# A change to a kernel

A Trainium2 kernel in raw Bass. Each change is traced through the code before it is run; then its result is given, and at the end why.

## The inputs

From the reference program:

~~~python
kernel_name = 'mk_seq_preln_d2_jaxref_r8_5e3e24'
~~~

The reference program's inputs, by name, type and shape:

~~~text
L0_attn_x: float32 [4, 1024, 128]
L0_attn_in_proj_w: bfloat16 [512, 128]
L0_attn_out_proj_w: bfloat16 [128, 256]
L0_attn_conv_w: bfloat16 [256, 1, 4]
L0_attn_conv_b: bfloat16 [256]
L0_attn_dt_proj_w: bfloat16 [256, 64]
L0_attn_dt_proj_b: bfloat16 [256]
L0_attn_x_proj_w: bfloat16 [96, 256]
L0_attn_A_log: bfloat16 [256, 16]
L0_attn_D_skip: bfloat16 [256]
L0_ffn_wg: float32 [128, 8]
L0_ffn_w1: float32 [8, 128, 512]
L0_ffn_w2: float32 [8, 512, 128]
L1_attn_sin: float32 [512, 8]
L1_attn_cos: float32 [512, 8]
L1_attn_decay: float32 [16, 2, 1]
L1_attn_Wq: float32 [128, 128]
L1_attn_Wv: float32 [128, 128]
L1_attn_Wo: float32 [128, 128]
L1_attn_Wg: float32 [128, 128]
L1_attn_ln_g: float32 [128]
L1_attn_ln_b: float32 [128]
L1_ffn_weight: float32 [128, 128]
L1_ffn_aux_weight1: float32 [128, 128]
L1_ffn_aux_weight2: float32 [128, 128]
L1_ffn_bias: float32 [128]
~~~

## The kernel

This version passes the check below. Parts that the changes do not touch are left out, as marked.

~~~python
import concourse.bass as bass
from concourse import mybir
from contextlib import ExitStack
class Stage:
    def __init__(self, sem, per):
        self.sem, self.per = sem, per
    def at(self, b, k):
        return b * self.per + (k + 1)
def mamba_moe_retention(nc: bass.Bass, x, w_bf, w_dt, vec_bf, w_f, vec_f, ffn_bias, w1, w2, out):
    fp32 = mybir.dt.float32
    bf16 = mybir.dt.bfloat16
    i32 = mybir.dt.int32
    ALU = mybir.AluOpType
    ACT = mybir.ActivationFunctionType
    AX = mybir.AxisListType
    P = 128
    B, L, M = x.shape
    T = L // P
    C = 512
    H = L // C
    TC = C // P
    ND = 2
    N = 16
    TAPS = 4
    PAD = TAPS - 1
    R = w_dt.shape[0]
    E, _, F = w1.shape
    NF = F // P
    CAP = B * L // E
    S = H * N
    EPS = 1e-5
    FAR = 65536.0
    x_v = x.rearrange("b (t p) m -> b p t m", p=P)
    out_v = out.rearrange("b (h t p) m -> b h p t m", p=P, h=H)
    slot_x = nc.dram_tensor("slot_x", (E * CAP, M), fp32, kind="Internal").ap()
    b_rows_d = nc.dram_tensor("b_rows_d", (N, L), bf16, kind="Internal").ap()
    slot_y = nc.dram_tensor("slot_y", (E * CAP, M), fp32, kind="Internal").ap()
    ctx = ExitStack()
    with ctx:
        def sb(name, shape, dt=fp32):
            return ctx.enter_context(nc.sbuf_tensor(name, shape, dt))
        def sem(name):
            return ctx.enter_context(nc.semaphore(name))
        stages = {}
        def stage(engine, name, per):
            s = Stage(sem(name), per)
            stages.setdefault(engine, []).append(s)
            return s
# ... lines 49 to 83 left out
        X = sb("X", [P, T, M])
# ... lines 85 to 97 left out
        u_n = sb("u_n", [P, ND, L], bf16)
        dtr = sb("dtr", [R, L], bf16)
        bct_n = sb("bct_n", [2 * N, L], bf16)
        sp_l = sb("sp_l", [P, ND, L])
        sp_r = sb("sp_r", [P, ND, L])
        sz = sb("sz", [P, ND, L], bf16)
        bct = sb("bct", [2 * N, L], bf16)
        delta = sb("delta", [P, ND, L], bf16)
        dtu = sb("dtu", [P, ND, L])
        b_rows = sb("b_rows", [P, N, L], bf16)
        AHEAD = 4
        dbu = sb("dbu", [P, AHEAD, ND, C])
        hs = sb("hs", [P, 2, ND, C])
        hc = sb("hc", [P, 2, ND, C])
        carry = sb("carry", [P, N, ND])
        yg = sb("yg", [P, ND, L], bf16)
        xa = sb("xa", [P, B * T, M])
        slot_all = sb("slot_all", [P, B * T], i32)
        gate_all = sb("gate_all", [P, B * T])
        xn1 = sb("xn1", [P, T, M])
        xn1T = sb("xn1T", [P, L])
        r_mx = sb("r_mx", [P, T])
        r_sh = sb("r_sh", [P, T, E])
        r_ex = sb("r_ex", [P, T, E])
        r_sm = sb("r_sm", [P, T])
# ... lines 123 to 140 left out
        xn2T = xn1T
        state = dbu[:, 0, :, :]
        ret = dbu[:, 1, :, :]
        sgate = hs[:, 0, :, :]
        retn = hs[:, 1, :, :]
        retT = hc[:, 0, :, :]
        y4 = hc[:, 1, :, :]
        x3 = dtu[:, :, :].rearrange("p d (t m) -> p (d t) m", m=M)
        xn2 = xn1
# ... lines 150 to 157 left out
        bank = [ctx.enter_context(nc.psum_tensor(f"bank{i}", [P, C], fp32)) for i in range(8)]
# ... lines 159 to 162 left out
        GB = 4
# ... lines 164 to 181 left out
        bctd, deld, dtud, szcp = [stage("dve", n, k) for n, k in (("bctd", H), ("deld", H), ("dtud", H), ("szcp", 1))]
        cb, summed = [stage("pe", n, S) for n in ("cb", "summed")]
        da, carr = stage("act", "da", ND * S), stage("act", "carr", ND * N)
        dbud = stage("pool", "dbud", S)
        scan, hcd = stage("dve", "scan", ND * S), stage("dve", "hcd", S)
        ygd = stage("dve", "ygd", ND * H)
        outp, tr1, lgt, cnt = [stage("pe", n, k) for n, k in
# ... lines 189 to 193 left out
        NR = 19
# ... lines 195 to 207 left out
        N_POOL, N_DVE = 13, 1 + 1 + ND * TAPS + ND + 5
        block = ctx.enter_context(nc.Block())
        def credit(eng, engine):
            for s in stages[engine]:
                eng.sem_inc(s.sem, 1)
        def wait(eng, s, b, k):
            eng.wait_ge(s.sem, s.at(b, k))
        def fence(eng, own):
            eng.sem_inc(own, 1)
        @block.sync
        def _(sp):
# ... lines 219 to 224 left out
            for k in range(2):
                sp.dma_start(ew1[:, k, :], w1[k]).then_inc(w1_in[k], 16)
                sp.dma_start(ew2[:, k, :].rearrange("p (f m) -> p f m", f=NF),
                             w2[k].rearrange("(f p) m -> p f m", p=P)).then_inc(w2_in[k], 16)
            def b_to_all(b, first=False):
                wait(sp, bce, b, H)
                fence(sp, sp_fence)
# ... lines 232 to 238 left out
                for g in range(N // GB):
# ... lines 240 to 242 left out
                    sp.dma_start(b_rows[:, g * GB:(g + 1) * GB, :],
                                 b_rows_d[g * GB:(g + 1) * GB, :].unsqueeze(0).to_broadcast([P, GB, L])).then_inc(b_in[g], 16)
            b_to_all(0, True)
            with sp.Fori(1, B) as b:
# ... lines 247 to 250 left out
            def slots_in(e, k):
                sp.dma_start(ex[:, k, :].rearrange("p (t m) -> p t m", t=TC),
                             slot_x[bass.ds((2 * e + k) * CAP, CAP), :].rearrange("(t p) m -> p t m", p=P)).then_inc(ex_in[k], 16)
# ... lines 254 to 280 left out
        def _(pool):
# ... lines 282 to 303 left out
            def inv_sqrt(vin, vtmp, vout, s_var, k_var, s_eps, s_out, b, k, cols):
                wait(pool, s_var, b, k_var)
                fence(pool, pool_fence)
                pool.tensor_scalar(vtmp, vin, EPS, None, ALU.add).then_inc(s_eps.sem, 1)
                wait(pool, s_eps, b, k + 1)
                pool.tensor_tensor(vout, vtmp, half_neg[:, 0:cols], ALU.pow).then_inc(s_out.sem, 1)
            def before(b, s):
                if s == 3:
                    inv_sqrt(mv[:, :, 1], ve[:, :], rstd[:, :], aggr, T, eps1, rs1, b, 0, T)
            SCATTER = 22
            def after(b, s):
                if s == 8:
                    inv_sqrt(mv1[:, :, 1], ve1[:, :], rstd1[:, :], aggr1, T, eps2, rs2, b, 0, T)
                if SCATTER <= s < SCATTER + T:
                    if s == SCATTER:
                        wait(pool, route, b, NR)
                        fence(pool, pool_fence)
                        pool.wait_ge(slots_zeroed, 16)
                    t = s - SCATTER
                    pool.indirect_dma_start(slot_x, bass.IndirectOffsetOnAxis(slot[:, t:t + 1], 0), xn1[:, t, :], None,
                                            bounds_check=E * CAP - 1, oob_is_err=False).then_inc(scattered, 16)
                if s == S - 1:
                    pool.wait_ge(scattered, b * (16 * T) + 16 * T)
                    fence(pool, sdone.sem)
            def turn(b, nxt=True, prev=True):
                for s in range(S):
                    h, n = divmod(s, N)
                    if n == 0:
                        wait(pool, dtud, b, h + 1)
                    if h == 0 and n % GB == 0:
                        pool.wait_ge(b_in[n // GB], b * 16 + 16)
                    if s >= AHEAD:
                        wait(pool, scan, b, ND * (s - AHEAD + 1))
                    elif prev:
                        wait(pool, scan, b - 1, ND * (S + s - AHEAD + 1))
                    pool.tensor_tensor(dbu[:, s % AHEAD, :, :], dtu[:, :, h * C:(h + 1) * C],
                                       b_rows[:, n, h * C:(h + 1) * C].unsqueeze(1).to_broadcast([P, ND, C]), ALU.mult).then_inc(dbud.sem, 1)
                    if nxt:
                        before(b + 1, s)
                    if prev:
                        after(b - 1, s)
            for s in range(S):
                before(0, s)
            turn(0, prev=False)
            with pool.Fori(1, B - 1) as b:
                turn(b)
            turn(B - 1, nxt=False)
            for s in range(S):
                after(B - 1, s)
            for k in range(2):
                pool.wait_ge(eo_out[k], 16 * (E // 2))
            def gather(b):
                wait(pool, x2d, b, 0)
                fence(pool, pool_fence)
                pool.memset(g_y[:, :, :], 0.0).then_inc(gprep.sem, 1)
                pool.tensor_copy(slot2[:, :], slot_all[:, bass.ds(b * T, T)]).then_inc(gprep.sem, 1)
                wait(pool, gprep, b, 2)
                fence(pool, pool_fence)
                for t in range(T):
                    pool.indirect_dma_start(g_y[:, t, :], None, slot_y, bass.IndirectOffsetOnAxis(slot2[:, t:t + 1], 0),
                                            bounds_check=E * CAP - 1, oob_is_err=False).then_inc(gathered[t // TC], 16)
            def norms(ln, s_var, s_eps, s_out, b):
                for h in range(H):
                    ts = slice(h * TC, (h + 1) * TC)
                    inv_sqrt(ln[1][:, ts, 1], ln[2][:, ts], ln[3][:, ts], s_var, TC * (h + 1), s_eps, s_out, b, h, TC)
            def results(b):
                wait(pool, sent, b, 0)
                for h in range(H):
                    wait(pool, fftd, b, h + 1)
                    fence(pool, pool_fence)
                    pool.tensor_tensor(res[:, h, :], x3[:, h * TC:(h + 1) * TC, :].rearrange("p t m -> p (t m)"), fft[:, h, :], ALU.add).then_inc(resd.sem, 1)
# ... lines 375 to 391 left out
        def _(act):
# ... lines 393 to 398 left out
            act.dma_start(slot_x.rearrange("(t p) m -> p t m", p=P),
                          zrow[:, :].unsqueeze(1).to_broadcast([P, E * CAP // P, M])).then_inc(slots_zeroed, 16)
            act.wait_ge(c_dve, 2)
            act.preload_act_table_set("natural_log_exp_and_others")
            act.activation(a_exp[:, :], a_log, ACT.Exp).then_inc(c_act, 1)
            def unit(b, j):
                h, m = divmod(j, 4)
                wait(act, inp, b, j + 1)
                src = bank[6 - j % 2][:, :]
                if m < ND:
                    act.activation(xin[:, m, PAD + h * C:PAD + (h + 1) * C], src, ACT.Copy).then_inc(ine.sem, 1)
                else:
                    act.activation(zb[:, m - ND, h * C:(h + 1) * C], src, ACT.Copy).then_inc(ine.sem, 1)
            def soft(b, k, part):
                h, d = divmod(k, ND)
                cs = slice(h * C, (h + 1) * C)
                if part == 0:
                    wait(act, dtp, b, k + 1)
                    act.activation(sp_l[:, d, cs], bank[6 - k % 2][:, :], ACT.Abs, bias=dt_b[:, d:d + 1]).then_inc(spa.sem, 1)
                    act.activation(sp_r[:, d, cs], bank[6 - k % 2][:, :], ACT.Relu, bias=dt_b[:, d:d + 1]).then_inc(spr.sem, 1)
                elif part == 1:
                    wait(act, spa, b, k + 1)
                    act.activation(sp_l[:, d, cs], sp_l[:, d, cs], ACT.Exp, scale=-1.0).then_inc(spe.sem, 1)
                else:
                    wait(act, spe, b, k + 1)
                    act.activation(sp_l[:, d, cs], sp_l[:, d, cs], ACT.Ln, bias=1.0).then_inc(spl.sem, 1)
            def before(b, s, first=False):
                if s == 6:
                    wait(act, xtr, b, 1)
                    wait(act, inp, b, 0)
                    act.activation(xnT[:, :], bank5b, ACT.Copy).then_inc(xte.sem, 1)
                if s in (8, 10, 12, 14):
                    if s == 8:
                        wait(act, conv, b, 0)
                        wait(act, szd, b, 0)
                    unit(b, s - 8)
                    unit(b, s - 7)
                if s == 18:
                    act.preload_act_table_set("silu_and_others")
                    wait(act, ine, b, 4 * H)
                    wait(act, szcp, b, 0)
                    for d in range(ND):
                        act.activation(sz_n[:, d, :], zb[:, d, :], ACT.Silu).then_inc(szd.sem, 1)
                    wait(act, dtud, b, 0)
                    if not first:
                        wait(act, summed, b - 1, N + 1)
                    for k in range(ND * H):
                        h, d = divmod(k, ND)
                        wait(act, conv, b, k + 1)
                        act.activation(u_n[:, d, h * C:(h + 1) * C], bank[6 - k % 2][:, :], ACT.Silu, bias=conv_b[:, d:d + 1]).then_inc(ud.sem, 1)
                    act.preload_act_table_set("natural_log_exp_and_others")
                if s == 21:
                    wait(act, bctd, b, 0)
                    for h in range(H):
                        wait(act, bcp, b, h + 1)
                        act.activation(bct_n[:, h * C:(h + 1) * C], bank[6 - h][0:2 * N, :], ACT.Copy).then_inc(bce.sem, 1)
                if s == 23:
                    for h in range(H):
                        wait(act, dtrp, b, h + 1)
                        act.activation(dtr[:, h * C:(h + 1) * C], bank[6 - h][0:R, :], ACT.Copy).then_inc(dtre.sem, 1)
                if s in (25, 26):
                    if s == 25:
                        wait(act, deld, b, 0)
                    soft(b, s - 25, 0)
                if s in (29, 30):
                    soft(b, s - 27, 0)
                if s in (27, 31):
                    for k in range(ND):
                        soft(b, (s - 27) // 2 + k, 1)
                if s in (28, 31):
                    for k in range(ND):
                        soft(b, (0 if s == 28 else ND) + k, 2)
            def after(b, s):
                if s in (10, 12):
                    h = (s - 10) // 2
                    wait(act, tr1, b, h + 1)
                    act.activation(xn1T[:, h * C:(h + 1) * C], bank[7][:, :], ACT.Copy).then_inc(te1.sem, 1)
                if s == 14:
                    wait(act, route, b, 2)
                    act.activation(r_ex[:, :, :], r_sh[:, :, :], ACT.Exp).then_inc(exd.sem, 1)
            def turn(b, nxt=True, prev=True):
                for s in range(S):
                    h, n = divmod(s, N)
                    if n == 0:
                        wait(act, deld, b, h + 1)
                    for d in range(ND):
                        if s >= 1:
                            wait(act, scan, b, ND * (s - 1) + d + 1)
                        elif prev:
                            wait(act, scan, b - 1, ND * (S - 1) + d + 1)
                        act.activation(bank[2 + d][:, :], delta[:, d, h * C:(h + 1) * C], ACT.Exp,
                                       scale=a_neg[:, d * N + n:d * N + n + 1]).then_inc(da.sem, 1)
                        if 1 <= s <= N:
                            act.activation(carry[:, s - 1, d:d + 1], hs[:, (s - 1) % 2, d, C - 1:C], ACT.Copy).then_inc(carr.sem, 1)
                    if nxt:
                        before(b + 1, s)
                    if prev:
                        after(b - 1, s)
            for s in range(S):
                before(0, s, True)
            act.wait_ge(c_dve, N_DVE)
            turn(0, prev=False)
            with act.Fori(1, B - 1) as b:
                turn(b)
            turn(B - 1, nxt=False)
            for s in range(S):
                after(B - 1, s)
# ... lines 506 to 517 left out
            def mixer_in(b):
                for h in range(H):
                    wait(act, tr2, b, h + 1)
                    act.activation(xn2T[:, h * C:(h + 1) * C], bank[0][:, :], ACT.Copy).then_inc(te2.sem, 1)
                for h in range(H):
                    wait(act, gp, b, h + 1)
                    act.activation(sgate[:, h, :], bank[3][:, :], ACT.Silu).then_inc(sgd.sem, 1)
            def mixer_affine(b):
                for h in range(H):
                    wait(act, trN, b, h + 1)
                    act.activation(retT[:, h, :], bank[6][:, :], ACT.Identity, bias=ln_b, scale=ln_g).then_inc(aff.sem, 1)
            def feed_forward(b):
                for h in range(H):
                    wait(act, tr3, b, h + 1)
                    act.activation(xn3T[:, h, :], bank[0][:, :], ACT.Copy).then_inc(te3.sem, 1)
                    wait(act, ffP, b, h + 1)
                    wait(act, resd, b, 0)
                    act.activation(fft[:, h, :], bank[6][:, :], ACT.Tanh).then_inc(fftd.sem, 1)
# ... lines 536 to 543 left out
        def _(dve):
# ... lines 545 to 550 left out
            for k in range(ND * TAPS):
                dve.tensor_scalar(diag[:, k, :], identb[:, :], conv_w[:, k:k + 1], None, ALU.mult).then_inc(c_dve, 1)
            for d in range(ND):
                dve.tensor_scalar(diag[:, ND * TAPS + d, :], identb[:, :], d_skip[:, d:d + 1], None, ALU.mult).then_inc(c_dve, 1)
            dve.memset(onesf[:, :], 1.0).then_inc(c_dve, 1)
            dve.memset(onesb[:, :], 1.0).then_inc(c_dve, 1)
            dve.memset(xin[:, :, 0:PAD], 0.0).then_inc(c_dve, 1)
            dve.memset(taken[:, :], -1.0).then_inc(c_dve, 1)
            dve.wait_ge(c_act, 1)
            dve.tensor_scalar(a_neg[:, :], a_exp[:, :], -1.0, None, ALU.mult).then_inc(c_dve, 1)
            dve.wait_ge(c_dve, N_DVE)
            def layer_norm(src, stv, mvv, rsv, dst, ks, s_st, s_ag, s_rs, rs_k, s_nr, b, k0):
                n = len(ks)
                for t in ks:
                    dve.bn_stats(stv[:, t, :], src(t)).then_inc(s_st.sem, 1)
                wait(dve, s_st, b, k0 + n)
                fence(dve, dve_fence)
                for t in ks:
                    dve.bn_aggr(mvv[:, t, :], stv[:, t, :]).then_inc(s_ag.sem, 1)
                wait(dve, s_ag, b, k0 + n)
                wait(dve, s_rs, b, rs_k)
                for t in ks:
                    dve.tensor_scalar(dst(t), src(t), mvv[:, t, 0:1], rsv[:, t:t + 1], ALU.subtract, ALU.mult).then_inc(s_nr.sem, 1)
            def over_e(v):
                return v.unsqueeze(2).to_broadcast([P, T, E])
            te = lambda v: v.rearrange("p e t -> p t e")
            flat = lambda v: v.rearrange("p e t -> p (e t)")
# ... lines 578 to 580 left out
            def routing(b, i):
                wait(dve, route, b, i)
                if i == 0:
                    wait(dve, lgt, b, 1)
                    ins = dve.reduce_max(r_mx[:, :], lg, AX.X)
                elif i == 1:
                    ins = dve.tensor_tensor(r_sh[:, :, :], lg, over_e(r_mx[:, :]), ALU.subtract)
                elif i == 2:
                    ins = dve.tensor_scalar(r_pr[:, :, :], r_sh[:, :, :], 0.0, None, ALU.is_ge)
                elif i == 3:
                    ins = dve.tensor_tensor(r_pr[:, :, :], r_pr[:, :, :], prio[:, :, :], ALU.mult)
                elif i == 4:
                    ins = dve.reduce_max(r_pm[:, :], r_pr[:, :, :], AX.X)
                elif i == 5:
                    ins = dve.tensor_tensor(te(mask[:, :, :]), r_pr[:, :, :], over_e(r_pm[:, :]), ALU.is_equal)
                elif i == 6:
                    wait(dve, exd, b, 1)
                    ins = dve.reduce_sum(r_sm[:, :], r_ex[:, :, :], AX.X)
                elif i == 7:
                    fence(dve, dve_fence)
                    ins = dve.reciprocal(gate_all[:, bass.ds(b * T, T)], r_sm[:, :])
                elif i == 8:
                    wait(dve, cnt, b, 1)
                    ins = dve.tensor_tensor_scan(flat(r_in[:, :, :]), keep_run[:, :], tot, 0.0, ALU.mult, ALU.add)
                elif i == 9:
                    ins = dve.tensor_tensor(flat(r_ex2[:, :, :]), flat(r_in[:, :, :]), tot, ALU.subtract)
                elif i == 10:
                    ins = dve.tensor_tensor(loc[:, :, :], r_ex2[:, :, :], cum, ALU.add)
                elif i == 11:
                    ins = dve.tensor_tensor(loc[:, :, :], loc[:, :, :], taken[:, :].unsqueeze(2).to_broadcast([P, E, T]), ALU.add)
                elif i == 12:
                    ins = dve.tensor_tensor(taken[:, :], taken[:, :], r_in[:, :, T - 1], ALU.add)
                elif i == 13:
                    ins = dve.tensor_scalar(pen[:, :, :], loc[:, :, :], float(CAP), FAR, ALU.is_ge, ALU.mult)
                elif i == 14:
                    ins = dve.tensor_tensor(loc[:, :, :], loc[:, :, :], e_base[:, :, :], ALU.add)
                elif i == 15:
                    ins = dve.tensor_tensor(loc[:, :, :], loc[:, :, :], pen[:, :, :], ALU.add)
                elif i == 16:
                    ins = dve.tensor_tensor(loc[:, :, :], loc[:, :, :], mask[:, :, :], ALU.mult)
                elif i == 17:
                    ins = dve.reduce_sum(slot_f[:, :], te(loc[:, :, :]), AX.X)
                else:
                    dve.tensor_scalar(slot_all[:, bass.ds(b * T, T)], slot_f[:, :], 1.0, None, ALU.mult).then_inc(slotd.sem, 1)
                    wait(dve, sdone, b, 0)
                    ins = dve.tensor_copy(slot[:, :], slot_f[:, :])
                ins.then_inc(route.sem, 1)
            def xa_tile(b, t):
                return xa[:, bass.ds(b * T + t, 1), :].rearrange("p t m -> p (t m)")
            def before(b, s, first=False):
                if s == 0:
                    dve.wait_ge(x_in, b * 16 + 16)
                    for t in range(T):
                        dve.bn_stats(st[:, t, :], X[:, t, :]).then_inc(stat.sem, 1)
                if s == 1:
                    wait(dve, stat, b, T)
                    fence(dve, dve_fence)
                    for t in range(T):
                        dve.bn_aggr(mv[:, t, :], st[:, t, :]).then_inc(aggr.sem, 1)
                if s == 4:
                    wait(dve, xtr, b, 0)
                    wait(dve, aggr, b, T)
                    wait(dve, rs1, b, 1)
                    for t in range(T):
                        dve.tensor_scalar(xnb[:, t, :], X[:, t, :], mv[:, t, 0:1], rstd[:, t:t + 1],
                                          ALU.subtract, ALU.mult).then_inc(nrm.sem, 1)
                if s == 30:
                    steps_of(b, 0, first)
            def gate_y(b, h):
                wait(dve, outp, b, 0)
                wait(dve, szcp, b, 1)
                for d in range(ND):
                    wait(dve, summed, b, N * (h + 1))
                    dve.tensor_tensor(yg[:, d, h * C:(h + 1) * C], bank[d][:, :], sz[:, d, h * C:(h + 1) * C],
                                      ALU.mult).then_inc(ygd.sem, 1)
            def after(b, s):
                if s == 0:
                    gate_y(b, 1)
                if s in (1, 3):
                    h = (s - 1) // 2
                    wait(dve, outp, b, h + 1)
                    dve.tensor_tensor(xa[:, bass.ds(b * T + h * TC, TC), :], xa[:, bass.ds(b * T + h * TC, TC), :],
                                      bank[7][:, :].rearrange("p (t m) -> p t m", t=TC), ALU.add).then_inc(x1d.sem, 1)
                if s == 4:
                    wait(dve, x1d, b, H)
                    fence(dve, dve_fence)
                    for t in range(T):
                        dve.bn_stats(st1[:, t, :], xa_tile(b, t)).then_inc(stat1.sem, 1)
                if s == 5:
                    wait(dve, stat1, b, T)
                    fence(dve, dve_fence)
                    for t in range(T):
                        dve.bn_aggr(mv1[:, t, :], st1[:, t, :]).then_inc(aggr1.sem, 1)
                if s in (8, 9):
                    if s == 8:
                        wait(dve, aggr1, b, T)
                        wait(dve, rs2, b, 1)
                        wait(dve, sdone, b, 0)
                    for t in range(TC * (s - 8), TC * (s - 7)):
                        dve.tensor_scalar(xn1[:, t, :], xa_tile(b, t), mv1[:, t, 0:1], rstd1[:, t:t + 1],
                                          ALU.subtract, ALU.mult).then_inc(nrm1.sem, 1)
                if 13 <= s < 13 + len(ROUTE_AT):
                    for i in ROUTE_AT[s - 13]:
                        routing(b, i)
            ROUTE_AT = ((0, 1), (2, 3), (4, 5), (6, 7), (8, 9, 10), (11, 12, 13), (14, 15, 16), (17, 18))
            def steps_of(b, h, first=False):
                cs = slice(h * C, (h + 1) * C)
                if not first:
                    wait(dve, cb, b - 1, N * (h + 1))
                    wait(dve, da, b - 1, ND * N * (h + 1))
                    wait(dve, dbud, b - 1, N * (h + 1))
                wait(dve, bce, b, h + 1)
                dve.tensor_copy(bct[:, cs], bct_n[:, cs]).then_inc(bctd.sem, 1)
                wait(dve, spr, b, ND * (h + 1))
                wait(dve, spl, b, ND * (h + 1))
                dve.tensor_tensor(delta[:, :, cs], sp_r[:, :, cs], sp_l[:, :, cs], ALU.add).then_inc(deld.sem, 1)
                wait(dve, deld, b, h + 1)
                wait(dve, ud, b, ND * (h + 1))
                dve.tensor_tensor(dtu[:, :, cs], delta[:, :, cs], u_n[:, :, cs], ALU.mult).then_inc(dtud.sem, 1)
            def turn(b, nxt=True, prev=True):
                for s in range(S):
                    h, n = divmod(s, N)
                    for d in range(ND):
                        k = ND * s + d
                        wait(dve, da, b, k + 1)
                        wait(dve, dbud, b, s + 1)
                        wait(dve, hcd, b, max(s - 1, 0))
                        if h == 1:
                            wait(dve, carr, b, ND * n + d + 1)
                        elif s >= 2:
                            wait(dve, carr, b, ND * (s - 2) + d + 1)
                        dve.tensor_tensor_scan(hs[:, s % 2, d, :], bank[2 + d][:, :], dbu[:, s % AHEAD, d, :],
                                               0.0 if h == 0 else carry[:, n, d:d + 1], ALU.mult, ALU.add).then_inc(scan.sem, 1)
                    wait(dve, cb, b, s + 1)
                    wait(dve, scan, b, ND * (s + 1))
                    wait(dve, summed, b, max(s - 1, 0))
                    dve.tensor_tensor(hc[:, s % 2, :, :], hs[:, s % 2, :, :], bank[4][:, :].unsqueeze(1).to_broadcast([P, ND, C]),
                                      ALU.mult).then_inc(hcd.sem, 1)
                    if prev:
                        after(b - 1, s)
                    if nxt:
                        before(b + 1, s)
                    if s == 2:
                        wait(dve, ygd, b, 0)
                        wait(dve, szd, b, ND)
                        dve.tensor_copy(sz[:, :, :], sz_n[:, :, :]).then_inc(szcp.sem, 1)
                    if s == 6:
                        steps_of(b, 1, not prev)
                    if s == N:
                        gate_y(b, 0)
            for s in range(S):
                before(0, s, True)
            turn(0, prev=False)
            dve.wait_ge(xa_in, 16 * B)
            with dve.Fori(1, B - 1) as b:
                turn(b)
            turn(B - 1, nxt=False)
            for s in range(S):
                after(B - 1, s)
            def expert_pair(e, first=False):
                for k in range(2):
                    wait(dve, etr, e, k + 1)
                    wait(dve, eup, e, 0)
                    dve.tensor_copy(exT[:, k, :], bank[k][:, :]).then_inc(ete.sem, 1)
                for k in range(2):
                    wait(dve, edn, e, k + 1)
                    if not first:
                        dve.wait_ge(eo_out[k], e * 16)
                    dve.tensor_copy(eo[:, k, :], bank[6 + k][:, :]).then_inc(eod.sem, 1)
            expert_pair(0, True)
# ... lines 751 to 753 left out
            dve.wait_ge(ffb_in, 16)
            dve.tensor_scalar(lam_row[:, :], onesf[:, 0:1].to_broadcast([P, C]), lam, None, ALU.mult).then_inc(c_dve, 1)
            dve.wait_ge(c_pe, 1)
            dve.tensor_copy(ffp[:, :], bank[0][:, 0:M]).then_inc(c_dve, 1)
# ... lines 758 to 760 left out
            def t4(v):
                return v.rearrange("p (t m) -> p t m", t=TC)
            def ln_stats(src, ln, h, s_st, s_ag, b):
                for t in range(h * TC, (h + 1) * TC):
                    dve.bn_stats(ln[0][:, t, :], src(t)).then_inc(s_st.sem, 1)
                wait(dve, s_st, b, TC * (h + 1))
                fence(dve, dve_fence)
                for t in range(h * TC, (h + 1) * TC):
                    dve.bn_aggr(ln[1][:, t, :], ln[0][:, t, :]).then_inc(s_ag.sem, 1)
            def ln_apply(src, dst, ln, h, s_ag, s_rs, s_nr, b):
                wait(dve, s_ag, b, TC * (h + 1))
                wait(dve, s_rs, b, h + 1)
                for t in range(h * TC, (h + 1) * TC):
                    dve.tensor_scalar(dst(t), src(t), ln[1][:, t, 0:1], ln[3][:, t:t + 1], ALU.subtract, ALU.mult).then_inc(s_nr.sem, 1)
            def x2_of(b):
                return lambda t: xa[:, bass.ds(b * T + t, 1), :].rearrange("p t m -> p (t m)")
            ret_of = lambda t: bank[4 + t // TC][:, (t % TC) * M:(t % TC + 1) * M]
            retn_of = lambda t: retn[:, t // TC, (t % TC) * M:(t % TC + 1) * M]
            def take_rows(b, h):
                dve.wait_ge(gathered[h], b * (16 * TC) + 16 * TC)
                for t in range(h * TC, (h + 1) * TC):
                    dve.scalar_tensor_tensor(x2_of(b)(t), g_y[:, t, :], gate_all[:, bass.ds(b * T + t, 1)], x2_of(b)(t),
                                             ALU.mult, ALU.add).then_inc(x2d.sem, 1)
                wait(dve, x2d, b, TC * (h + 1))
                fence(dve, dve_fence)
                ln_stats(x2_of(b), ln_a, h, stat2, aggr2, b)
            def norm_rows(b, h):
                ln_apply(x2_of(b), lambda t: xn2[:, t, :], ln_a, h, aggr2, rs3, nrm2, b)
            def retain(b, h):
                wait(dve, vq, b, h + 1)
                dve.tensor_tensor_scan(state[:, h, :], lam_row[:, :], bank[1][:, :],
                                       0.0 if h == 0 else state[:, h - 1, C - 1:C], ALU.mult, ALU.add).then_inc(stated.sem, 1)
                wait(dve, stated, b, h + 1)
                wait(dve, trY, b, 0)
                dve.tensor_tensor(ret[:, h, :], state[:, h, :], bank[2][:, :], ALU.mult).then_inc(retd.sem, 1)
            def ret_stats(b, h):
                wait(dve, trY, b, h + 1)
                fence(dve, dve_fence)
                ln_stats(ret_of, ln_y, h, yst, yag, b)
            def ret_norm(b, h):
                ln_apply(ret_of, retn_of, ln_y, h, yag, rs4, ynr, b)
            def gate_ret(b, h):
                wait(dve, aff, b, h + 1)
                wait(dve, sgd, b, h + 1)
                dve.tensor_tensor(y4[:, h, :], retT[:, h, :], sgate[:, h, :], ALU.mult).then_inc(y4d.sem, 1)
            def residual(b, h):
                wait(dve, oP, b, h + 1)
                wait(dve, resd, b, 0)
                dve.tensor_tensor(x3[:, h * TC:(h + 1) * TC, :], xa[:, bass.ds(b * T + h * TC, TC), :], t4(bank[7][:, :]), ALU.add).then_inc(x3d.sem, 1)
                wait(dve, x3d, b, h + 1)
                fence(dve, dve_fence)
                ln_stats(lambda t: x3[:, t, :], ln_f, h, stat3, aggr3, b)
            def norm_ff(b, h):
                ln_apply(lambda t: x3[:, t, :], lambda t: xn3[:, t, :], ln_f, h, aggr3, rs5, nrm3, b)
# ... lines 815 to 841 left out
        def _(pe):
# ... lines 843 to 848 left out
            def before(b, s):
                if s == 5:
                    wait(pe, nrm, b, T)
                    wait(pe, spr, b, 0)
                    for t in range(T):
                        last = pe.transpose(bank5b[:, t * P:(t + 1) * P], xnb[:, t, :], identb[:, :])
                    last.then_inc(xtr.sem, 1)
                if s in (7, 9, 11, 13):
                    if s == 7:
                        wait(pe, xte, b, 1)
                    for j in (s - 7, s - 6):
                        h, m = divmod(j, 4)
                        wait(pe, ine, b, max(j - 1, 0))
                        pe.matmul(bank[6 - j % 2][:, :], w_in[:, m * P:(m + 1) * P], xnT[:, h * C:(h + 1) * C],
                                  start=True, stop=True).then_inc(inp.sem, 1)
                if s in (16, 18):
                    for k in (s - 16, s - 15):
                        h, d = divmod(k, ND)
                        wait(pe, ine, b, 4 * H)
                        if k >= 2:
                            wait(pe, ud, b, k - 1)
                        for i in range(TAPS):
                            last = pe.matmul(bank[6 - k % 2][:, :], diag[:, d * TAPS + i, :], xin[:, d, h * C + i:h * C + i + C],
                                             start=(i == 0), stop=(i == TAPS - 1))
                        last.then_inc(conv.sem, 1)
                if s in (20, 22):
                    for h in range(H):
                        if s == 20:
                            wait(pe, ud, b, ND * H)
                            o, w, st_ = bank[6 - h][0:2 * N, :], slice(R, R + 2 * N), bcp
                        else:
                            wait(pe, bce, b, h + 1)
                            o, w, st_ = bank[6 - h][0:R, :], slice(0, R), dtrp
                        for d in range(ND):
                            last = pe.matmul(o, w_xp[:, d, w], u_n[:, d, h * C:(h + 1) * C], start=(d == 0), stop=(d == ND - 1))
                        last.then_inc(st_.sem, 1)
                if s in (24, 28):
                    for k in ((0, 1) if s == 24 else (2, 3)):
                        h, d = divmod(k, ND)
                        if h == 0:
                            wait(pe, dtre, b, H)
                        else:
                            wait(pe, spr, b, k - 1)
                        pe.matmul(bank[6 - k % 2][:, :], wdt[:, d * P:(d + 1) * P], dtr[:, h * C:(h + 1) * C], start=True, stop=True).then_inc(dtp.sem, 1)
            def after(b, s):
                if s in (0, 2):
                    h = s // 2
                    wait(pe, ygd, b, ND * (h + 1))
                    wait(pe, route, b, 0)
                    wait(pe, x1d, b, h)
                    for t in range(TC):
                        tk = slice((h * TC + t) * P, (h * TC + t + 1) * P)
                        for d in range(ND):
                            last = pe.matmul(bank[7][:, t * M:(t + 1) * M], yg[:, d, tk], w_out[:, d, :],
                                             start=(d == 0), stop=(d == ND - 1))
                    last.then_inc(outp.sem, 1)
                if s in (9, 11):
                    h = (s - 9) // 2
                    wait(pe, nrm1, b, TC * (h + 1))
                    wait(pe, x1d, b, H)
                    wait(pe, te1, b, h)
                    for t in range(TC):
                        last = pe.transpose(bank[7][:, t * P:(t + 1) * P], xn1[:, h * TC + t, :], ident[:, :])
                    last.then_inc(tr1.sem, 1)
                if s == 13:
                    wait(pe, te1, b, H)
                    for t in range(T):
                        last = pe.matmul(bank[7][:, t * E:(t + 1) * E], xn1T[:, t * P:(t + 1) * P], w_gate, start=True, stop=True)
                    last.then_inc(lgt.sem, 1)
                if s == 16:
                    wait(pe, route, b, 6)
                    m2 = mask[:, :, :].rearrange("p e t -> p (e t)")
                    pe.matmul(bank[7][:, 0:E * T], tri[:, :], m2, start=True, stop=True)
                    pe.matmul(bank[7][:, E * T:2 * E * T], onesb[:, :], m2, start=True, stop=True).then_inc(cnt.sem, 1)
            def sum_states(b, s):
                h, n = divmod(s, N)
                wait(pe, hcd, b, s + 1)
                if n == 0:
                    wait(pe, ygd, b, ND * h)
                for d in range(ND):
                    if n == 0:
                        pe.matmul(bank[d][:, :], diag[:, ND * TAPS + d, :], u_n[:, d, h * C:(h + 1) * C], start=True, stop=False)
                    last = pe.matmul(bank[d][:, :], ident[:, :], hc[:, s % 2, d, :], start=False, stop=(n == N - 1))
                last.then_inc(summed.sem, 1)
            def turn(b, nxt=True, prev=True):
                for s in range(S):
                    h, n = divmod(s, N)
                    if n == 0:
                        wait(pe, bctd, b, h + 1)
                    wait(pe, hcd, b, s)
                    pe.matmul(bank[4][:, :], sel[:, n, :], bct[:, h * C:(h + 1) * C], start=True, stop=True).then_inc(cb.sem, 1)
                    if s:
                        sum_states(b, s - 1)
                    elif prev:
                        sum_states(b - 1, S - 1)
                    if nxt:
                        before(b + 1, s)
                    if prev:
                        after(b - 1, s)
            for s in range(S):
                before(0, s)
            turn(0, prev=False)
            with pe.Fori(1, B - 1) as b:
                turn(b)
            turn(B - 1, nxt=False)
            sum_states(B - 1, S - 1)
            for s in range(S):
# ... lines 956 to 983 left out
            pe.wait_ge(c_dve, N_DVE + 3)
            def rows_T(b, h, first=False):
                wait(pe, nrm2, b, TC * (h + 1))
                if not first:
                    wait(pe, te3, b - 1, 0)
                wait(pe, te2, b, h)
                for t in range(TC):
                    last = pe.transpose(bank[0][:, t * P:(t + 1) * P], xn2[:, h * TC + t, :], ident[:, :])
                last.then_inc(tr2.sem, 1)
            def project(b, h):
                cs = slice(h * C, (h + 1) * C)
                wait(pe, te2, b, h + 1)
                wait(pe, retd, b, h)
                pe.matmul(bank[1][:, :], wv, xn2T[:, cs], start=True, stop=True)
                pe.matmul(bank[2][:, :], wq, xn2T[:, cs], start=True, stop=True).then_inc(vq.sem, 1)
                wait(pe, sgd, b, h)
                pe.matmul(bank[3][:, :], wg_, xn2T[:, cs], start=True, stop=True).then_inc(gp.sem, 1)
            def ret_T(b, h):
                wait(pe, retd, b, h + 1)
                wait(pe, ynr, b, 0)
                for t in range(TC):
                    last = pe.transpose(bank[4 + h][:, t * P:(t + 1) * P], ret[:, h, t * P:(t + 1) * P], ident[:, :])
                last.then_inc(trY.sem, 1)
            def retn_T(b, h):
                wait(pe, ynr, b, TC * (h + 1))
                if h == 0:
                    wait(pe, fftd, b, 0)
                else:
                    wait(pe, aff, b, h)
                for t in range(TC):
                    last = pe.transpose(bank[6][:, t * P:(t + 1) * P], retn[:, h, t * M:(t + 1) * M], ident[:, :])
                last.then_inc(trN.sem, 1)
            def project_out(b, h):
                wait(pe, y4d, b, h + 1)
                wait(pe, x3d, b, h)
                for t in range(TC):
                    last = pe.matmul(bank[7][:, t * M:(t + 1) * M], y4[:, h, t * P:(t + 1) * P], wo, start=True, stop=True)
                last.then_inc(oP.sem, 1)
# ... lines 1022 to 1059 left out
def kernel(**inputs):
# ... lines 1061 to 1065 left out
    P = 128
    def by_part(v):
        d = v.shape[0] // P
        return v.reshape(d, P, -1).transpose(1, 0, 2).reshape(P, -1)
    arrays = {
# ... lines 1071 to 1078 left out
        "ffn_bias": np.tile(a["L1_ffn_bias"], 4)[None, :],
# ... lines 1080 to 1084 left out
    args = [nc.dram_tensor(k, v.shape, mb.dt.from_np(v.dtype), kind="ExternalInput").ap() for k, v in arrays.items()]
    out = nc.dram_tensor("out", a["L0_attn_x"].shape, mb.dt.float32, kind="ExternalOutput").ap()
# ... lines 1087 to 1089 left out
~~~

## The check

Each version is built for the chip and then run in the instruction-level simulator with its race detector on. The run must end, and the outputs must be finite and agree with the reference within bounds. A version can fail by a data race, a semaphore race, a deadlock, NaN or inf, wrong values, a read of memory that it has not written, or a refusal by the build. The simulator fills memory that was never written with NaN and refuses most reads of bytes that still belong to an earlier tile. The race detector takes semaphore waits and drains, with what follows from them, as order. Queue order serves between TensorE's matmuls and transposes, except in the row-tile case below; on another engine it does not order a compute instruction's write after an earlier compute instruction's read, whatever the distance. It also counts as data races, when nothing orders them, two engines on one PSUM bank and 32-partition quadrant, reads included; two matmuls from different row tiles of one tiling mode into one bank and quadrant; and two Pool instructions in which different Q7 cores both read or both write the same 16 partitions, the cores being counted from each operand's start partition. A wait on an engine's compute instruction covers its earlier compute instructions. Most reads of SBUF or PSUM bytes last written under another tensor's name are refused, padding included.

## Change 1, to the kernel above

~~~diff
--- before.py
+++ after.py
@@ -107,7 +107,8 @@
         b_rows = sb("b_rows", [P, N, L], bf16)
         AHEAD = 4
         dbu = sb("dbu", [P, AHEAD, ND, C])
-        hs = sb("hs", [P, 2, ND, C])
+        HB = 3
+        hs = sb("hs", [P, HB, ND, C])
         hc = sb("hc", [P, 2, ND, C])
         carry = sb("carry", [P, N, ND])
         yg = sb("yg", [P, ND, L], bf16)
@@ -433,7 +434,7 @@
                         wait(act, szd, b, 0)
                     unit(b, s - 8)
                     unit(b, s - 7)
-                if s == 18:
+                if s == 19:
                     act.preload_act_table_set("silu_and_others")
                     wait(act, ine, b, 4 * H)
                     wait(act, szcp, b, 0)
@@ -447,33 +448,33 @@
                         wait(act, conv, b, k + 1)
                         act.activation(u_n[:, d, h * C:(h + 1) * C], bank[6 - k % 2][:, :], ACT.Silu, bias=conv_b[:, d:d + 1]).then_inc(ud.sem, 1)
                     act.preload_act_table_set("natural_log_exp_and_others")
-                if s == 21:
+                if s == 22:
                     wait(act, bctd, b, 0)
                     for h in range(H):
                         wait(act, bcp, b, h + 1)
                         act.activation(bct_n[:, h * C:(h + 1) * C], bank[6 - h][0:2 * N, :], ACT.Copy).then_inc(bce.sem, 1)
-                if s == 23:
+                if s == 24:
                     for h in range(H):
                         wait(act, dtrp, b, h + 1)
                         act.activation(dtr[:, h * C:(h + 1) * C], bank[6 - h][0:R, :], ACT.Copy).then_inc(dtre.sem, 1)
-                if s in (25, 26):
-                    if s == 25:
+                if s in (26, 27):
+                    if s == 26:
                         wait(act, deld, b, 0)
-                    soft(b, s - 25, 0)
+                    soft(b, s - 26, 0)
+                if s in (28, 31):
+                    for k in range(ND):
+                        soft(b, (0 if s == 28 else ND) + k, 1)
+                if s in (29, 31):
+                    for k in range(ND):
+                        soft(b, (0 if s == 29 else ND) + k, 2)
                 if s in (29, 30):
                     soft(b, s - 27, 0)
-                if s in (27, 31):
-                    for k in range(ND):
-                        soft(b, (s - 27) // 2 + k, 1)
-                if s in (28, 31):
-                    for k in range(ND):
-                        soft(b, (0 if s == 28 else ND) + k, 2)
             def after(b, s):
                 if s in (10, 12):
                     h = (s - 10) // 2
                     wait(act, tr1, b, h + 1)
                     act.activation(xn1T[:, h * C:(h + 1) * C], bank[7][:, :], ACT.Copy).then_inc(te1.sem, 1)
-                if s == 14:
+                if s == 15:
                     wait(act, route, b, 2)
                     act.activation(r_ex[:, :, :], r_sh[:, :, :], ACT.Exp).then_inc(exd.sem, 1)
             def turn(b, nxt=True, prev=True):
@@ -489,7 +490,7 @@
                         act.activation(bank[2 + d][:, :], delta[:, d, h * C:(h + 1) * C], ACT.Exp,
                                        scale=a_neg[:, d * N + n:d * N + n + 1]).then_inc(da.sem, 1)
                         if 1 <= s <= N:
-                            act.activation(carry[:, s - 1, d:d + 1], hs[:, (s - 1) % 2, d, C - 1:C], ACT.Copy).then_inc(carr.sem, 1)
+                            act.activation(carry[:, s - 1, d:d + 1], hs[:, (s - 1) % HB, d, C - 1:C], ACT.Copy).then_inc(carr.sem, 1)
                     if nxt:
                         before(b + 1, s)
                     if prev:
@@ -654,19 +655,19 @@
                     dve.tensor_tensor(yg[:, d, h * C:(h + 1) * C], bank[d][:, :], sz[:, d, h * C:(h + 1) * C],
                                       ALU.mult).then_inc(ygd.sem, 1)
             def after(b, s):
-                if s == 0:
+                if s == 1:
                     gate_y(b, 1)
-                if s in (1, 3):
-                    h = (s - 1) // 2
+                if s in (2, 4):
+                    h = (s - 2) // 2
                     wait(dve, outp, b, h + 1)
                     dve.tensor_tensor(xa[:, bass.ds(b * T + h * TC, TC), :], xa[:, bass.ds(b * T + h * TC, TC), :],
                                       bank[7][:, :].rearrange("p (t m) -> p t m", t=TC), ALU.add).then_inc(x1d.sem, 1)
-                if s == 4:
+                if s == 5:
                     wait(dve, x1d, b, H)
                     fence(dve, dve_fence)
                     for t in range(T):
                         dve.bn_stats(st1[:, t, :], xa_tile(b, t)).then_inc(stat1.sem, 1)
-                if s == 5:
+                if s == 6:
                     wait(dve, stat1, b, T)
                     fence(dve, dve_fence)
                     for t in range(T):
@@ -679,8 +680,8 @@
                     for t in range(TC * (s - 8), TC * (s - 7)):
                         dve.tensor_scalar(xn1[:, t, :], xa_tile(b, t), mv1[:, t, 0:1], rstd1[:, t:t + 1],
                                           ALU.subtract, ALU.mult).then_inc(nrm1.sem, 1)
-                if 13 <= s < 13 + len(ROUTE_AT):
-                    for i in ROUTE_AT[s - 13]:
+                if 14 <= s < 14 + len(ROUTE_AT):
+                    for i in ROUTE_AT[s - 14]:
                         routing(b, i)
             ROUTE_AT = ((0, 1), (2, 3), (4, 5), (6, 7), (8, 9, 10), (11, 12, 13), (14, 15, 16), (17, 18))
             def steps_of(b, h, first=False):
@@ -697,6 +698,15 @@
                 wait(dve, deld, b, h + 1)
                 wait(dve, ud, b, ND * (h + 1))
                 dve.tensor_tensor(dtu[:, :, cs], delta[:, :, cs], u_n[:, :, cs], ALU.mult).then_inc(dtud.sem, 1)
+            def times_c(b, s, first=False):
+                wait(dve, cb, b, s + 1)
+                wait(dve, scan, b, ND * (s + 1))
+                if s:
+                    wait(dve, summed, b, s - 1)
+                elif not first:
+                    wait(dve, summed, b - 1, S - 1)
+                dve.tensor_tensor(hc[:, s % 2, :, :], hs[:, s % HB, :, :], bank[4][:, :].unsqueeze(1).to_broadcast([P, ND, C]),
+                                  ALU.mult).then_inc(hcd.sem, 1)
             def turn(b, nxt=True, prev=True):
                 for s in range(S):
                     h, n = divmod(s, N)
@@ -704,29 +714,31 @@
                         k = ND * s + d
                         wait(dve, da, b, k + 1)
                         wait(dve, dbud, b, s + 1)
-                        wait(dve, hcd, b, max(s - 1, 0))
+                        if s:
+                            wait(dve, hcd, b, max(s + 1 - HB, 0))
+                        elif prev:
+                            wait(dve, hcd, b - 1, S - 1)
                         if h == 1:
                             wait(dve, carr, b, ND * n + d + 1)
-                        elif s >= 2:
-                            wait(dve, carr, b, ND * (s - 2) + d + 1)
-                        dve.tensor_tensor_scan(hs[:, s % 2, d, :], bank[2 + d][:, :], dbu[:, s % AHEAD, d, :],
+                        elif s >= HB:
+                            wait(dve, carr, b, ND * (s - HB) + d + 1)
+                        dve.tensor_tensor_scan(hs[:, s % HB, d, :], bank[2 + d][:, :], dbu[:, s % AHEAD, d, :],
                                                0.0 if h == 0 else carry[:, n, d:d + 1], ALU.mult, ALU.add).then_inc(scan.sem, 1)
-                    wait(dve, cb, b, s + 1)
-                    wait(dve, scan, b, ND * (s + 1))
-                    wait(dve, summed, b, max(s - 1, 0))
-                    dve.tensor_tensor(hc[:, s % 2, :, :], hs[:, s % 2, :, :], bank[4][:, :].unsqueeze(1).to_broadcast([P, ND, C]),
-                                      ALU.mult).then_inc(hcd.sem, 1)
+                    if s:
+                        times_c(b, s - 1, not prev)
+                    elif prev:
+                        times_c(b - 1, S - 1)
                     if prev:
                         after(b - 1, s)
                     if nxt:
                         before(b + 1, s)
-                    if s == 2:
+                    if s == 3:
                         wait(dve, ygd, b, 0)
                         wait(dve, szd, b, ND)
                         dve.tensor_copy(sz[:, :, :], sz_n[:, :, :]).then_inc(szcp.sem, 1)
                     if s == 6:
                         steps_of(b, 1, not prev)
-                    if s == N:
+                    if s == N + 1:
                         gate_y(b, 0)
             for s in range(S):
                 before(0, s, True)
@@ -735,6 +747,7 @@
             with dve.Fori(1, B - 1) as b:
                 turn(b)
             turn(B - 1, nxt=False)
+            times_c(B - 1, S - 1)
             for s in range(S):
                 after(B - 1, s)
             def expert_pair(e, first=False):
@@ -871,9 +884,9 @@
                             last = pe.matmul(bank[6 - k % 2][:, :], diag[:, d * TAPS + i, :], xin[:, d, h * C + i:h * C + i + C],
                                              start=(i == 0), stop=(i == TAPS - 1))
                         last.then_inc(conv.sem, 1)
-                if s in (20, 22):
+                if s in (21, 23):
                     for h in range(H):
-                        if s == 20:
+                        if s == 21:
                             wait(pe, ud, b, ND * H)
                             o, w, st_ = bank[6 - h][0:2 * N, :], slice(R, R + 2 * N), bcp
                         else:
@@ -882,8 +895,8 @@
                         for d in range(ND):
                             last = pe.matmul(o, w_xp[:, d, w], u_n[:, d, h * C:(h + 1) * C], start=(d == 0), stop=(d == ND - 1))
                         last.then_inc(st_.sem, 1)
-                if s in (24, 28):
-                    for k in ((0, 1) if s == 24 else (2, 3)):
+                if s in (25, 28):
+                    for k in ((0, 1) if s == 25 else (2, 3)):
                         h, d = divmod(k, ND)
                         if h == 0:
                             wait(pe, dtre, b, H)
@@ -891,8 +904,8 @@
                             wait(pe, spr, b, k - 1)
                         pe.matmul(bank[6 - k % 2][:, :], wdt[:, d * P:(d + 1) * P], dtr[:, h * C:(h + 1) * C], start=True, stop=True).then_inc(dtp.sem, 1)
             def after(b, s):
-                if s in (0, 2):
-                    h = s // 2
+                if s in (0, 3):
+                    h = s // 3
                     wait(pe, ygd, b, ND * (h + 1))
                     wait(pe, route, b, 0)
                     wait(pe, x1d, b, h)
@@ -915,7 +928,7 @@
                     for t in range(T):
                         last = pe.matmul(bank[7][:, t * E:(t + 1) * E], xn1T[:, t * P:(t + 1) * P], w_gate, start=True, stop=True)
                     last.then_inc(lgt.sem, 1)
-                if s == 16:
+                if s == 17:
                     wait(pe, route, b, 6)
                     m2 = mask[:, :, :].rearrange("p e t -> p (e t)")
                     pe.matmul(bank[7][:, 0:E * T], tri[:, :], m2, start=True, stop=True)
~~~

### Trace

1. Hunks in order.
   - `hs` grows from 2 slots to `HB = 3`, by 4096 bytes a partition.
   - ACT `before`: Silu/conv 18→19, `bct_n` 21→22, `dtr` 23→24. Softplus part 0 moves to 26, 27, 29, 30, part 1 to 28, 31, part 2 to 29, 31.
   - ACT `after`: `r_ex` 14→15. The carry copy reads slot `(s - 1) % HB`.
   - DVE `after`: `gate_y(b, 1)` 0→1, residual 1,3→2,4, stats 4→5, aggr 5→6, routing from 13→14.
   - New `times_c`: the C product (hc, bank 4, `hcd`) now runs one step late. Scan waits change. `sz` copy 2→3, `gate_y(b, 0)` 16→17, plus one trailing `times_c(B - 1, S - 1)`.
   - PE: x-projections 20,22→21,23, dt projection 24→25 (28 stays), output projection 0,2→0,3, counts 16→17.

2. Counting rule: `at` gives `b * per + k + 1`, and `credit` supplies the 1, so `wait(s, b, k)` means k completions in batch b and all earlier batches. The printed widths give S = 32, N = 16, H = 2, ND = 2, T = 8.

3. Does a scan overwrite a slot of `hs` whose product is not read yet? Step s reuses the slot of s-3, and `wait(dve, hcd, b, max(s + 1 - HB, 0))` asks for s-2 products, steps 0..s-3. For s=3 this is 1, product 0, issued at step 1. For s=31 it is 29, product 28. Across batches 32 is not a multiple of 3: step 0 uses slot 0, last used by step 30, and `wait(dve, hcd, b - 1, S - 1)` covers products 0..30. Step 1 uses slot 1, last used by 31; count 0 of batch b includes that product, issued in step 0. Step 2 uses slot 2, last used by 29, also covered. Turn 0 has no earlier user.

4. Does a scan overwrite `hs` before ACT has copied the carry? In h=0, s=3 waits `carr` for step 0, and s=15 for step 12. In h=1 the wait is only `ND * n + d + 1`: at s=16 it asks for carry 0, whereas slot 1 last held step 13. Is that copy ordered? It was issued at ACT step 14, ahead of `da` of step 16, which the scan awaits with `wait(dve, da, b, k + 1)`; an awaited compute instruction covers the engine's earlier compute instructions. At s=17 the old user is 14, copied at ACT step 15; at s=18 it is 15, copied at ACT step 16, before `da` 18. All close through `da`. The carry's own read follows ACT's `scan` wait for s-1.

5. `hc` has 2 slots. `times_c(b, s)` waits `summed` to s-1, so sums 0..s-2 are done: s=2 needs sum 0. For s=0 it waits `summed, b - 1, S - 1`, covering step 30, the previous user of slot 0. For s=1, count 0 of batch b covers step 31. The scan's result is awaited by `scan, ND * (s + 1)`. The first product of turn 0 receives `first=True`, since `not prev` is true there.

6. Bank 4: PE step s waits `hcd, b, s` before its C matmul, so product s-1 has been read. That product runs in DVE step s and needs `cb` s, made in PE step s-1. No cycle. At the turn edge PE waits for all of b-1, which DVE issues in step 0 of turn b with `times_c(b - 1, S - 1)`; it needs scans that depend on ACT and Pool, not on PE's step 0. The last turn is finished by the trailing call before PE's trailing `sum_states`.

7. Banks 0 and 1. `gate_y(b, 0)` at step 17 waits `summed` 16, which PE step 16 produces after product 15. PE step 17's sum of step 16 restarts these banks only after `ygd` 2; it also needs product 16, which DVE issues earlier in step 17. At the turn edge, PE step 0 sums step 31, `gate_y(b, 1)` follows in DVE step 1, and PE step 1 waits `ygd`; product 0 precedes that gate. Had the gates been behind a wait on PE's new sum there would be a cycle, but none is.

8. `sz` is recopied at step 3, after the gate of step 1, under `wait(dve, ygd, b, 0)`. `szd` came from ACT step 19 of the turn before.

9. ACT step 19 against PE step 18: PE's third convolution waits `ud` 1, which only ACT step 19 gives. ACT step 19 first needs scan 18, which needs product 15 by `hcd` 16, `da` 18 and Pool. None needs PE past step 17. ACT also waits `summed, N + 1`, PE step 17, released by the gate in DVE step 17. PE has already issued `cb` of step 18 before it blocks, so DVE can pass step 19. ACT supplies `ud` 1 and 2, PE returns `conv` 3 and 4. The hand-off closes.

10. The rest of the prefetch. PE 21 needs all `ud` (ACT 19), ACT 22 reads banks 6 and 5, PE 23 waits `bce`, ACT 24 reads them, PE 25 waits `dtre, b, H`, ACT 26 and 27 read. PE 28 waits `spr` 1 and 2, then ACT 29 and 30 read. Parts 1 and 2 of k=0,1 fall at 28 and 29 after `spa` 2. At 31 the part 1 block is written before part 2, so `spe` rises before it is awaited. DVE step 30 needs `spl` 2 from ACT 29, so it is met. The prologue uses the same order.

11. The post-mixer chain. PE 0 waits `ygd` 2; DVE 2 waits `outp` 1; PE 3 gives h = 3//3 = 1 and waits `x1d` 1 and `ygd` 4; DVE 4 waits `outp` 2. Stats 5 and aggr 6 precede Pool's step 8 inverse root, and DVE 8 waits `rs2`. Pool step 8 itself needs only scan 4. Each has its producer in an earlier step or earlier in the same one.

12. Routing: PE 13 logits, DVE 14 items 0 and 1, ACT 15 exp after `route` 2, DVE 16 items 4 and 5, PE 17 counts after `route` 6, DVE 17 item 6 after `exd`, DVE 18 item 8 after `cnt`. PE 17 does not need DVE 18. The last items run at step 21, before Pool's scatter at 22, which waits `route` 19. Pool's input for step 22 precedes that wait. Bank 7 is handed over by `lgt`, `route` and `cnt`, so engines do not meet on it; the Trainium skill's PSUM page makes such a bank and quadrant meeting an error even for two readers.

13. `sgate` and `retn` still name slots 0 and 1, `[P, ND, C]` each, under the same tensor name. Products 30 and 31, their last readers, precede the DVE work on which the mixer phase depends. Space grows by 4 KiB; left-out allocations prevent a total. `b_to_all` is partly left out, but its printed `bce` wait still has its producer, one step later.

14. Weighing: no race, cycle or unwritten read was found. The riskiest new access is the three-slot reuse across the turn edge and in h=1; it is closed by `wait(dve, hcd, b - 1, S - 1)` and by the `da` wait covering the earlier carry copies. The remaining doubt is the unprinted memory total and left-out lines. The forecast is a pass.

Verdict before the run: it passes the check (chance of passing: 86 in 100).

### Result

The version passed the check.

## Why change 1 passed

A near version failed with a data race:

~~~text
RaceCondition: Single-core race (core 0)
WRITE(hs) without proper synchronization with prior op READ(hs) which is Activation instruction #53, but this WRITE is only synchronized with Activation instructions through #52.
Prior Instruction I-1079 : ACT Activation out=[dt.float32@carry_set+4:[[32, 128], [1, 1]]] in=[dt.float32@hs_set+511:[[3072, 128], [1, 1]], 0, 1, 0] func=ActivationFunctionType.Copy  update:S[carr]++1
[cut]
~~~

From that version to this one:

~~~diff
--- before.py
+++ after.py
@@ -491,5 +491,5 @@
                                        scale=a_neg[:, d * N + n:d * N + n + 1]).then_inc(da.sem, 1)
                         if 1 <= s <= N:
-                            act.activation(carry[:, s - 1, d:d + 1], hs[:, (s - 1) % 2, d, C - 1:C], ACT.Copy).then_inc(carr.sem, 1)
+                            act.activation(carry[:, s - 1, d:d + 1], hs[:, (s - 1) % HB, d, C - 1:C], ACT.Copy).then_inc(carr.sem, 1)
                     if nxt:
                         before(b + 1, s)
~~~

The risky part is that the modulus of `hs` appears in three places on two engines, DVE and ACT, and all must agree. DVE writes `hs[:, s % HB, d, :]`, `times_c` reads `hs[:, s % HB, :, :]`, and ACT copies the carry from `hs[:, (s - 1) % HB, d, C - 1:C]`.

The near version left `% 2` in the ACT copy. The message's pair can be placed. The output `carry_set+4` is `carry[:, 2, 0]`, so this is the copy at ACT step 3. The input `hs_set+511`, with a row of 3072, is slot 0, d 0, last column. At step 3 the scan writes slot 3 % 3 = 0. Its `wait(dve, da, b, k + 1)` is for `da` 7, whose activation stands directly before that copy. Its `carr` wait is for 1. The order thus ends at #52, while the copy is #53. State 2 also lies in slot 2, so the copy names the wrong slot; its values were not run to a comparison.

With `% HB` the copy reads slot 2, which scan 5 overwrites only after `carr` 5, exactly that copy. The checker's rule, seen in the message, decides: a write needs a wait that covers the earlier read on another engine.

On a chip. No chip run of this version is shown, and a pass in the simulator leaves that open.

The trace in hindsight. The forecast was right. Step 4 decided the point the near version breaks: s=3 awaits carry 0, and the h=1 reuses at 16, 17 and 18 follow copies at ACT steps 14, 15 and 16. Recounting confirms these, and step 3's turn-edge slots.

Step 11 is false in "Pool step 8 itself needs only scan 4". At step 8 Pool also waits `b_in[2]`, since 8 is a multiple of `GB`, and its `inv_sqrt` waits `aggr1` for 8. The chain still closes, because DVE issues `aggr1` at step 6.

Step 14's doubt about left-out space is settled by the build's acceptance. Step 13 could not form that total.

To carry over. When a ring buffer's depth changes, recompute the slot at every reader, including the small copies on another engine, and check that the overwriting instruction's wait covers that copy rather than the instruction just before it.
